# A change to a kernel

A Trainium2 kernel in raw Bass. Each change is traced through the code before it is run; then its result is given, and at the end why.

## The inputs

From the reference program:

~~~python
kernel_name = 'mk_vit_tower_d1_tok_img256_r4_4801e3'
~~~

The reference program's inputs, by name, type and shape:

~~~text
x: float32 [4, 1, 224, 224]
L0_tok_pe_w: float32 [64, 1, 4, 4]
L0_tok_pe_b: float32 [64]
L0_tok_pe_ng: float32 [64]
L0_tok_pe_nb: float32 [64]
L0_tok_n1g: float32 [2, 64]
L0_tok_n1b: float32 [2, 64]
L0_tok_qkv_w: float32 [2, 192, 64]
L0_tok_qkv_b: float32 [2, 192]
L0_tok_rpb: float32 [2, 169, 8]
L0_tok_proj_w: float32 [2, 64, 64]
L0_tok_proj_b: float32 [2, 64]
L0_tok_n2g: float32 [2, 64]
L0_tok_n2b: float32 [2, 64]
L0_tok_w1: float32 [2, 256, 64]
L0_tok_b1: float32 [2, 256]
L0_tok_w2: float32 [2, 64, 256]
L0_tok_b2: float32 [2, 64]
L0_attn_ln1_g: float32 [64]
L0_attn_ln1_b: float32 [64]
L0_attn_qkv_w: float32 [64, 192]
L0_attn_qkv_b: float32 [192]
L0_attn_bias_table: float32 [1023]
L0_attn_scale: float32 []
L0_attn_proj_w: float32 [64, 64]
L0_attn_proj_b: float32 [64]
L0_attn_ln2_g: float32 [64]
L0_attn_ln2_b: float32 [64]
L0_ffn_gamma: float32 [64]
L0_ffn_beta: float32 [64]
L0_ffn_Wr: float32 [64, 8]
L0_ffn_br: float32 [8]
L0_ffn_W1: float32 [8, 64, 128]
L0_ffn_b1: float32 [8, 128]
L0_ffn_W2: float32 [8, 128, 64]
L0_ffn_b2: float32 [8, 64]
~~~

## The kernel

This version passes the check below. Parts that the changes do not touch are left out, as marked.

~~~python
import concourse.bass as bass
from concourse import mybir
from contextlib import ExitStack
F32 = mybir.dt.float32
BF16 = mybir.dt.bfloat16
U32 = mybir.dt.uint32
ALU = mybir.AluOpType
ACT = mybir.ActivationFunctionType
AX = mybir.AxisListType.X
B, HW, C = 4, 56, 64
PAIRS = B // 2
TP = 2 * HW
GW = 8
GROUPS = HW // GW
HALF = GW // 2 * TP
WS, NH, HD = 7, 8, 8
WN = WS * WS
NW = HW // WS
SHIFT = WS // 2
SCALE = HD ** -0.5
SLOT = 64
# ... lines 22 to 29 left out
AK = 96
E, HID = 8, 128
# ... lines 32 to 45 left out
SIGNALS = {
# ... lines 47 to 90 left out
    "outputs_ready": "TensorE: a chunk's outputs",
    "outputs_staged": "GpSimd: a group's outputs are in the projection's buffer",
    "patchT_ready": "VectorE: transposed patches are in SBUF",
# ... lines 94 to 100 stand in the diff
    "qk_ready": "TensorE: a chunk's queries and keys",
    "queries_evacuated": "ScalarE: a chunk's queries are in SBUF",
    "queries_split": "VectorE: a query tile's low part",
# ... lines 104 to 128 left out
def build(nc, img, out, d):
    d["dens"] = nc.dram_tensor("dens", (B * N,), F32).ap()
    ctx = ExitStack()
    with ctx:
        def sb(name, shape, dt=F32):
            return ctx.enter_context(nc.sbuf_tensor(name, shape, dt))
# ... lines 135 to 137 left out
            def at(self, n):
                return n + self.past
        on = {name: Signal(name) for name in (*LOADS, *SIGNALS)}
        def ended(**counts):
            for name, n in counts.items():
                on[name].past += n
# ... lines 144 to 149 left out
        ident = sb("ident", [128, 128])
# ... lines 151 to 157 left out
        bank = [ctx.enter_context(nc.psum_tensor(f"bank{i}", [128, 512], F32)) for i in range(8)]
        def col(name, p0=0, p1=C):
            return cols[p0:p1, COLS.index(name):COLS.index(name) + 1]
# ... lines 161 to 200 left out
            e.wait_ge(on["evacuated"].sem, on["evacuated"].at(2 * n))
# ... lines 202 to 225 left out
        with ExitStack() as part:
# ... lines 227 to 243 left out
                    e.memset(neghalf[:], -0.5).then_inc(on["cleared"].sem, 1)
                    e.memset(px[:, :, :, 4 * HW:], 0.0).then_inc(on["cleared"].sem, 1)
                    e.memset(xr[:, PAIRS * HW:, :], 0.0).then_inc(on["cleared"].sem, 1)
                    e.wait_ge(on["cleared"].sem, on["cleared"].at(3))
                    def body(n, p, w, p1, w1):
                        norm_gpsimd(e, n)
                        e.wait_ge(on["normalised"].sem, on["normalised"].at(n + 1))
                        e.tensor_tensor(gained[:], normed[:, p], row("peg"), ALU.mult).then_inc(on["gain_applied"].sem, 1)
                        e.wait_ge(on["gain_applied"].sem, on["gain_applied"].at(n + 1))
                        e.tensor_tensor(group(p, w), gained[:], row("pen"), ALU.add).then_inc(on["embedded"].sem, 1)
                        e.wait_ge(on["embedded"].sem, on["embedded"].at(n + 1))
# ... lines 255 to 259 left out
                    e.wait_ge(on["cleared"].sem, on["cleared"].at(3))
# ... lines 261 to 291 left out
                    def body(n, p, w, p1, w1):
                        e.wait_ge(on["conv_biased"].sem, on["conv_biased"].at(n))
                        convolve(n + 1, p1)
                    loop_groups(e, body)
            G = PAIRS * GROUPS
# ... lines 297 to 300 left out
        def swin_block(l):
            shift = SHIFT * l
            with ExitStack() as part:
                def psb(name, shape, dt=F32):
                    return part.enter_context(nc.sbuf_tensor(f"{name}_{l}", shape, dt))
                yo = psb("yo", [128, B, YW, YH])
                ywin = psb("ywin", [C + 1, 2, NW, SLOT])
                qwin = psb("qwin", [C + WN, 2, NW, SLOT])
# ... lines 309 to 339 stand in the diff
                    @block.vector
                    def _(e):
                        norm_centre(e, group(0, 0), 0, 0)
                        def body(n, p, w, p1, w1):
                            norm_variance(e, n)
                            e.nop(nofuse=True)
                            norm_centre(e, group(p1, w1), p1, n + 1)
                            norm_scale(e, p, n, freed=(on["transposed"], 2 * n))
# ... lines 348 to 352 left out
                    def _(e):
                        e.wait_ge(on["cleared"].sem, on["cleared"].at(6))
                        norm_scalar(e, 0, 0)
                        def body(n, p, w, p1, w1):
                            norm_scalar(e, p1, n + 1)
                            for half in range(2):
                                e.wait_ge(on["transposed"].sem, on["transposed"].at(2 * n + half + 1))
                                e.nop(nofuse=True)
                                e.activation(yo[0:C, 2 * p:2 * p + 2, bass.ds(w + 4 * half, 4), 0:HW]
                                                  .rearrange("c b w h -> c w b h"),
                                                  bank[half][0:C, 0:HALF].rearrange("c (w b h) -> c w b h", w=4, b=2),
# ... lines 364 to 370 stand in the diff
                            to = kbd[C:C + WN, k, s]
                            m = (2 if w_edge else 0) if s == NW - 1 else 1 if w_edge else None
# ... lines 373 to 391 left out
                def windows(w_from, w_to):
                    chunks, pairs = (w_to - w_from) * B, (w_to - w_from) * B * 4
                    def tokens(b, w):
                        return yo[:, b, bass.ds(WS * w + shift, WS), shift:shift + HW].rearrange("c w (s r) -> c s w r", r=WS)
                    def slots(ap):
# ... lines 397 to 434 stand in the diff
                                    last = e.matmul(S[g % 2][64 * a:64 * a + 64, 0:NH * WN], qwin[:, k, s],
# ... lines 436 to 450 stand in the diff
                                        s = 2 * g + a
                                        last = e.matmul(O[32 * hp:32 * hp + 32, s * SLOT:(s + 1) * SLOT], vbd[:, k, s, hp],
                                                        pT[:, g % 2, 128 * hp + 64 * a:128 * hp + 64 * a + 64],
# ... lines 454 to 478 stand in the diff
                            e.nop(nofuse=True).then_inc(on["probs_evacuated"].sem, 2)
                            def head(n, b, w, k):
                                e.wait_ge(on["qk_ready"].sem, on["qk_ready"].at(n + 1))
                                e.activation(qwin[0:C, k].rearrange("c s t -> c (s t)"), QK[0:C, :], ACT.Identity,
                                                  scale=SCALE, bias=qbias[:, l:l + 1]).then_inc(on["queries_evacuated"].sem, 1)
                                e.wait_ge(on["keys_by_head"].sem, on["keys_by_head"].at(n))
                                e.activation(ksb[:].rearrange("c s t -> c (s t)"), QK[C:128, :], ACT.Identity,
# ... lines 486 to 514 stand in the diff
                            def shift_scores(n, g):
                                e.wait_ge(on["scores_ready"].sem, on["scores_ready"].at(4 * n + g + 1))
# ... lines 517 to 541 stand in the diff
                        @block.vector
                        def _(e):
                            bias_rows(e, True)
                            e.wait_ge(on["bias_set"].sem, on["bias_set"].at(2 * NW))
# ... lines 546 to 560 left out
                            e.wait_ge(on["outputs_evacuated"].sem, on["outputs_evacuated"].at(n))
# ... lines 562 to 566 left out
                            last.then_inc(on["outputs_ready"].sem, 1)
                            e.wait_ge(on["outputs_evacuated"].sem, on["outputs_evacuated"].at(n + 1))
# ... lines 569 to 575 left out
                        def body(n, p, w, p1, w1):
                            e.wait_ge(on["outputs_ready"].sem, on["outputs_ready"].at(n + 1))
                            e.copy(ysb[0:C, p], bank[2 * p][0:C, 0:HALF])
                            e.copy(ysb[C:, p], bank[2 * p + 1][0:C, 0:HALF]).then_inc(on["outputs_evacuated"].sem, 1)
# ... lines 580 to 582 left out
                        def body(n, p, w, p1, w1):
                            e.wait_ge(on["projected"].sem, on["projected"].at(n + 1))
                            e.nop(nofuse=True)
                            halves = group(p, w).rearrange("t (h w) c -> t h w c", h=2)
                            e.tensor_tensor(halves, halves, bank[4 + p][0:TP, :].rearrange("t (w h c) -> t h w c", h=2, c=C),
                                            ALU.add).then_inc(on["residual_added"].sem, 1)
                        loop_groups(e, body)
                G = 2 * GROUPS
                ended(outputs_ready=G, outputs_evacuated=G, projected=G, residual_added=G)
            with ExitStack() as part:
                def psb(name, shape, dt=F32):
                    return part.enter_context(nc.sbuf_tensor(f"{name}_{l}", shape, dt))
                y = psb("mlp_in", [AK, GW, TP])
                hid = psb("mlp_hid", [128, 2, GW, TP])
                ysb = psb("mlp_out", [128, HALF])
                w1, w2 = psb("w1", [AK, 2 * HID]), psb("w2", [128, 2, C])
# ... lines 599 to 601 left out
                        e.dma_start(w1[:], d["w1"][:, l]).then_inc(on["mlp_weights_loaded"].sem, 16)
# ... lines 603 to 606 left out
                        e.memset(y[C:AK], 0.0).then_inc(on["cleared"].sem, 1)
                        e.wait_ge(on["cleared"].sem, on["cleared"].at(1))
# ... lines 609 to 612 left out
                        def body(n, p, w, p1, w1_):
                            norm_squares(e, p, n + 2)
                            norm_gpsimd(e, n + 2)
# ... lines 616 to 631 left out
                        def evacuate_tokens(n):
                            for half in range(2):
                                e.wait_ge(on["transposed"].sem, on["transposed"].at(2 * n + half + 1))
                                e.activation(y[0:C, 4 * half:4 * half + 4].rearrange("c w t -> c (w t)"), bank[half][0:C, 0:HALF],
                                                  ACT.Identity, scale=col(f"n2g{l}"), bias=col(f"n2b{l}")).then_inc(on["evacuated"].sem, 1)
# ... lines 637 to 644 left out
                        def body(n, p, w, p1, w1_):
                            evacuate_tokens(n + 1)
                            e.wait_ge(on["outputs_ready"].sem, on["outputs_ready"].at(n + 1))
                            e.activation(ysb[:], bank[6][:, 0:HALF], ACT.Identity, bias=col(f"b2{l}", 0, 128)
                                         ).then_inc(on["outputs_evacuated"].sem, 1)
                            gelus(n + 1)
# ... lines 651 to 656 left out
                                e.wait_ge(on["evacuated"].sem, on["evacuated"].at(2 * n + half + 1))
# ... lines 658 to 662 left out
                        e.wait_ge(on["cleared"].sem, on["cleared"].at(1))
# ... lines 664 to 668 left out
                            e.wait_ge(on["outputs_evacuated"].sem, on["outputs_evacuated"].at(n))
# ... lines 670 to 674 left out
                            last.then_inc(on["outputs_ready"].sem, 1)
                            hidden(n + 1)
                            e.wait_ge(on["outputs_evacuated"].sem, on["outputs_evacuated"].at(n + 1))
# ... lines 678 to 682 left out
                G = 2 * GROUPS
# ... lines 684 to 688 left out
        with ExitStack() as part:
            def psb(name, shape, dt=F32):
                return part.enter_context(nc.sbuf_tensor(name, shape, dt))
# ... lines 692 to 720 left out
                        e.dma_start(to[:], bass.AP(src.tensor, 0, [[1, TP], [1, to.shape[1]]])).then_inc(on["tables_loaded"].sem, 16)
                    e.dma_start(flip[:], d["flip"]).then_inc(on["tables_loaded"].sem, 16)
                    e.wait_ge(on["tables_loaded"].sem, on["tables_loaded"].at(16 * 9))
# ... lines 724 to 727 left out
                        e.memset(a, v).then_inc(on["cleared"].sem, 1)
                        e.wait_ge(on["cleared"].sem, on["cleared"].at(i + 1))
# ... lines 730 to 734 left out
                        e.tensor_scalar(t[:, at], bank[2 + i % 2][0:TP, 0:at.stop - at.start], col("last", 0, TP), None,
                                             ALU.subtract).then_inc(on["bias_set"].sem, 1)
                    norm_centre(e, group(0, 0), 0, 0)
                    def body(n, p, w, p1, w1):
                        norm_variance(e, n, weight=1 + EPS, extra=EPS ** 2)
                        e.nop(nofuse=True)
                        norm_centre(e, group(p1, w1), p1, n + 1)
                        norm_scale(e, p, n, freed=(on["transposed"], 2 * n))
# ... lines 743 to 746 left out
                    e.wait_ge(on["tables_loaded"].sem, on["tables_loaded"].at(16 * 9))
# ... lines 748 to 766 left out
            S, M, X, O = bank[0:4], bank[4:6], bank[6], bank[7]
# ... lines 768 to 792 left out
                            e.wait_ge(on["denominators_read"].sem, on["denominators_read"].at(b * QT + q + 1))
# ... lines 794 to 804 left out
                        e.wait_ge(on["denominators_ready"].sem, on["denominators_ready"].at(Q))
# ... lines 806 to 837 left out
                                e.wait_ge(on["keys_evacuated"].sem, on["keys_evacuated"].at(QT * b + t - 3))
# ... lines 839 to 851 left out
                            last.then_inc(on["values_ready"].sem, 1)
                            if g == 0:
                                e.wait_ge(on["denominators_read"].sem, on["denominators_read"].at(b * QT))
                                query(b, 0, b * QT)
                        e.wait_ge(on["keys_evacuated"].sem, on["keys_evacuated"].at(QT * b + QT))
# ... lines 857 to 862 left out
                    def scores(U, t):
                        e.wait_ge(on["attn_exponentials"].sem, on["attn_exponentials"].at(U + t + 1))
                        e.matmul(S[t % 4][0:TP, 0:HALF], kst[:, TP * t:TP * (t + 1)], qst[:], start=True, stop=True
                                 ).then_inc(on["attn_scored"].sem, 1)
# ... lines 867 to 872 left out
                        last.then_inc(on["denominators_ready"].sem, 1)
# ... lines 874 to 903 left out
                                    e.wait_ge(on["denominators_read"].sem, on["denominators_read"].at(Q))
# ... lines 905 to 919 left out
                        e.wait_ge(on["denominators_ready"].sem, on["denominators_ready"].at(Q + 1))
                        e.wait_ge(on["row_free"].sem, on["row_free"].at(Q))
                        e.copy(denrow[:], X[0:1, 0:HALF]).then_inc(on["denominators_read"].sem, 1)
# ... lines 923 to 933 left out
                                e.wait_ge(on["values_ready"].sem, on["values_ready"].at(4 * b + t - 2))
# ... lines 935 to 979 left out
                        e.tensor_reduce(out=rmx[:], in_=tmx[:], axis=AX, op=ALU.max).then_inc(on["maxima_ready"].sem, 1)
                        e.wait_ge(on["maxima_ready"].sem, on["maxima_ready"].at(Q + 1))
# ... lines 982 to 986 left out
                        e.wait_ge(on["values_ready"].sem, on["values_ready"].at(4 * b))
# ... lines 988 to 993 left out
                                                   ).then_inc(on["keys_evacuated"].sem, 1)
# ... lines 995 to 1014 left out
                                e.wait_ge(on["denominators_ready"].sem, on["denominators_ready"].at(Q))
# ... lines 1016 to 1039 left out
            ended(tokens_staged=B, values_ready=4 * B, values_evacuated=4 * B, keys_ready=Q, keys_evacuated=Q, keys_rounded=Q,
                  query_ready=Q, query_rounded=Q, queries_split=Q, tile_scored=u, tile_maximum=u + 2, tile_biased=12 * late,
                  maxima_ready=Q, row_maximum=Q, maximum_moved=Q, maximum_set=Q, query_set=Q, attn_scored=u,
# ... lines 1043 to 1048 left out
            rden = psb("attn_rden", [TP, PAIRS * HW])
            gained = psb("attn_gained", [TP, GW, C])
            with nc.Block() as block:
# ... lines 1052 to 1057 left out
                                        ).then_inc(on["tables_loaded"].sem, 16)
# ... lines 1059 to 1061 left out
                        e.wait_ge(on["outputs_evacuated"].sem, on["outputs_evacuated"].at(n))
# ... lines 1063 to 1067 left out
                        last.then_inc(on["outputs_ready"].sem, 1)
                        e.wait_ge(on["outputs_evacuated"].sem, on["outputs_evacuated"].at(n + 1))
                        e.wait_ge(on["outputs_normalised"].sem, on["outputs_normalised"].at(n))
# ... lines 1071 to 1076 left out
                    def body(n, p, w, p1, w1):
                        e.wait_ge(on["outputs_ready"].sem, on["outputs_ready"].at(n + 1))
                        e.copy(ysb[0:C, p], bank[2 * p][0:C, 0:HALF])
                        e.copy(ysb[C:, p], bank[2 * p + 1][0:C, 0:HALF]).then_inc(on["outputs_evacuated"].sem, 1)
                        norm_scalar(e, p, n)
# ... lines 1082 to 1084 left out
                    e.wait_ge(on["tables_loaded"].sem, on["tables_loaded"].at(16 * B))
# ... lines 1086 to 1095 left out
                                        .broadcast_to([TP, 2, 4, C]), ALU.mult).then_inc(on["outputs_normalised"].sem, 1)
# ... lines 1097 to 1101 left out
                    def body(n, p, w, p1, w1):
                        norm_variance(e, n)
                        if p1 is not None:
                            take(n + 1, p1, w1)
                        norm_scale(e, p, n, freed=(on["gain_applied"], n))
                    loop_but_last(e, body)
                @block.gpsimd
                def _(e):
                    def body(n, p, w, p1, w1):
# ... lines 1111 to 1117 left out
                        e.tensor_tensor(group(p, w), group(p, w), gained[:], ALU.add).then_inc(on["residual_added"].sem, 1)
                        e.wait_ge(on["residual_added"].sem, on["residual_added"].at(n + 1))
                    loop_groups(e, body)
            G = 2 * GROUPS
            norm_ended(G, G)
            ended(outputs_ready=G, outputs_evacuated=G, gain_applied=G, output_ready=G, residual_added=G, projected=G,
                  tables_loaded=16 * B, weights_scaled=2, outputs_normalised=G, projection_biased=G)
        with ExitStack() as part:
            def psb(name, shape, dt=F32):
# ... lines 1127 to 1133 stand in the diff
            atf = psb("atf", [TP, GW, 2])
            lead, tanh = psb("lead", [TP, GW]), psb("tanh", [TP, GW])
            share = psb("share", [TP, 2, GW])
            one = psb("one", [TP, 2, GW, E])
            gate = psb("gate", [TP, 2, GW, E])
            ysb = psb("ysb", [128, 2, E // 2, HALF])
# ... lines 1140 to 1145 stand in the diff
                def _(e):
                    for to, src in ((wr, d["wr"]), (ew1, d["ew1"]), (ew2, d["ew2"]),
                                    (eb2, d["eb2"]),
                                    (number, d["number"].unsqueeze(0).broadcast_to([TP, E]))):
                        e.dma_start(to[:], src).then_inc(on["tables_loaded"].sem, 16)
                    e.wait_ge(on["tables_loaded"].sem, on["tables_loaded"].at(16 * 5))
# ... lines 1152 to 1159 left out
                    def body(n, p, w, p1, w1):
                        norm_squares(e, p1, n + 1)
                        norm_gpsimd(e, n + 1)
                        e.wait_ge(on["mixed"].sem, on["mixed"].at(GW * (n + 1)))
                        e.nop(nofuse=True)
                        e.tensor_tensor(group(p, w), group(p, w), mix[:, p], ALU.add).then_inc(on["residual_added"].sem, 1)
                    loop_groups(e, body)
                @block.vector
                def _(e):
# ... lines 1169 to 1171 left out
                    def body(n, p, w, p1, w1):
# ... lines 1173 to 1213 left out
                        for x in range(GW):
# ... lines 1215 to 1217 left out
                            e.tensor_reduce(out=mix[:, p, x], in_=yw[:, x % 2].rearrange("t (e c) -> t c e", e=E), axis=AX,
                                                 op=ALU.add).then_inc(on["mixed"].sem, 1)
                    loop_groups(e, body)
# ... lines 1221 to 1257 stand in the diff
                        e.wait_ge(on["expert_gelu"].sem, on["expert_gelu"].at(2 * E * n + 2 * k + 4))
                        e.wait_ge(on["outputs_evacuated"].sem, on["outputs_evacuated"].at(E * n + k))
# ... lines 1260 to 1262 left out
                        last.then_inc(on["outputs_ready"].sem, 1)
                    def by_token(n, x):
                        e.wait_ge(on["outputs_evacuated"].sem, on["outputs_evacuated"].at(E * n + (4 if x < 4 else 8)))
                        e.wait_ge(on["expert_weighted"].sem, on["expert_weighted"].at(GW * n + x + 1))
                        for j in range(E // 2):
# ... lines 1268 to 1290 stand in the diff
            ended(tables_loaded=16 * 5, ones_set=2, transposed=2 * G + 2, evacuated=2 * G + 2)
        with nc.Block() as block:
# ... lines 1293 to 1299 left out
def layouts(i):
    import numpy as np
    t = {k: np.asarray(v) for k, v in i.items()}
    T = lambda k: t["L0_tok_" + k]
# ... lines 1304 to 1329 left out
    c, r = np.divmod(np.arange(WN), WS)
    rel = (r[:, None] - r[None, :] + WS - 1) * (2 * WS - 1) + c[:, None] - c[None, :] + WS - 1
# ... lines 1332 to 1341 stand in the diff
        heads[HD * h:HD * (h + 1), h] = 1
    vmask[0:64, 0:8] = 1
    vmask[64:128, 8:16] = 1
# ... lines 1345 to 1347 left out
    x = {"cols": cols, "rows": rows, "ident": np.eye(128, dtype=f), "pew": pew.reshape(128, GW * C),
         "wqk": T("qkv_w")[:, 0:2 * C].transpose(2, 0, 1), "wv": wv, "pw": pw.reshape(128, BLOCKS, C),
# ... lines 1350 to 1356 stand in the diff
         "ext": ext, "flip": np.eye(TP, dtype=f)[::-1], "bias2": np.stack([A("qkv_b")[C:2 * C], A("qkv_b")[0:C]], 1), "extq": extq, "number": np.arange(E, dtype=f)}
    return x
# ... lines 1359 to 1369 left out
~~~

## The check

Each version is built for the chip and then run in the instruction-level simulator with its race detector on. The run must end, and the outputs must be finite and agree with the reference within bounds. A version can fail by a data race, a semaphore race, a deadlock, NaN or inf, wrong values, a read of memory that it has not written, or a refusal by the build. The simulator fills memory that was never written with NaN and refuses most reads of bytes that still belong to an earlier tile. The race detector takes semaphore waits and drains, with what follows from them, as order. Queue order serves between TensorE's matmuls and transposes, except in the row-tile case below; on another engine it does not order a compute instruction's write after an earlier compute instruction's read, whatever the distance. It also counts as data races, when nothing orders them, two engines on one PSUM bank and 32-partition quadrant, reads included; two matmuls from different row tiles of one tiling mode into one bank and quadrant; and two Pool instructions in which different Q7 cores both read or both write the same 16 partitions, the cores being counted from each operand's start partition. A wait on an engine's compute instruction covers its earlier compute instructions. Most reads of SBUF or PSUM bytes last written under another tensor's name are refused, padding included.

## Change 1, to the kernel above

~~~diff
--- before.py
+++ after.py
@@ -94,7 +94,10 @@
     "patches_ready": "VectorE: a group's pixels by patch",
     "patches_transposed": "TensorE: a group's patches, transposed",
     "probs_evacuated": "ScalarE: transposed exponentials are in SBUF",
-    "probs_transposed": "TensorE: exponentials, transposed",
+    "exponentials_summed": "VectorE: their sums for a pair of windows",
+    "sums_inverted": "VectorE: the sums' reciprocals",
+    "probs_normalised": "VectorE: a pair of windows' softmax",
+    "probs_transposed": "TensorE: the softmax, transposed",
     "projected": "TensorE: a group's projection",
     "projection_biased": "VectorE: a group's projection with its bias",
     "qbias_ready": "VectorE: the scaled query biases",
@@ -309,31 +312,30 @@
                 ksb = psb("ksb", [C, NW, SLOT])
                 kbd = psb("kbd", [C + WN, 2, NW, NH, WN])
                 vbd = psb("vbd", [128, 2, NW, HP, 32])
-                P = psb("P", [128, 2, NH, SLOT])
+                P = psb("P", [128, 4, NH, SLOT])
                 pT = psb("pT", [128, 2, 512])
                 mx = psb("mx", [128, 2, NH])
-                osb = psb("osb", [128, 512])
-                rden = psb("rden", [128, 512])
-                sel, heads, vmask = psb("sel", [128, 128]), psb("heads", [C, NH]), psb("vmask", [128, 16])
+                total = psb("total", [128, 2, 2, NH])
+                heads, vmask = psb("heads", [C, NH]), psb("vmask", [128, 16])
                 rpb = psb("rpb", [C + WN, NH, WN])
                 masks = psb("masks", [C + WN, 3, WN])
                 with nc.Block() as block:
                     @block.sync
                     def _(e):
-                        for to, src in ((sel[:], d["sel"]), (heads[:], d["heads"]), (vmask[:], d["vmask"]),
+                        for to, src in ((heads[:], d["heads"]), (vmask[:], d["vmask"]),
                                         (rpb[C:C + WN], d["rpb"][:, l]), (masks[C:C + WN], d["masks"])):
                             e.dma_start(to, src).then_inc(on["tables_loaded"].sem, 16)
                         for k in range(2):
                             for s in range(NW):
                                 e.dma_start(qwin[C:C + WN, k, s, 0:WN], d["ident"][0:WN, 0:WN]).then_inc(on["tables_loaded"].sem, 16)
-                        e.wait_ge(on["tables_loaded"].sem, on["tables_loaded"].at(16 * (5 + 2 * NW)))
+                        e.wait_ge(on["tables_loaded"].sem, on["tables_loaded"].at(16 * (4 + 2 * NW)))
                     @block.gpsimd
                     def _(e):
                         for i, a in enumerate((ywin[0:C], qwin[:, :, :, WN:], P[:], vbd[:], yo[0:C, :, HW:, :],
                                                yo[0:C, :, 0:HW, HW:])):
                             e.memset(a, 0.0).then_inc(on["cleared"].sem, 1)
                             e.wait_ge(on["cleared"].sem, on["cleared"].at(i + 1))
-                        for i, a in enumerate((ywin[C:C + 1], vbd[0:C, :, :, :, 16:17], vbd[C:128, :, :, :, 17:18])):
+                        for i, a in enumerate((ywin[C:C + 1], vbd[0:C, :, :, :, 16:17])):
                             e.memset(a, 1.0).then_inc(on["ones_set"].sem, 1)
                             e.wait_ge(on["ones_set"].sem, on["ones_set"].at(i + 1))
                         loop_groups(e, lambda n, p, w, p1, w1: norm_gpsimd(e, n))
@@ -364,7 +366,7 @@
                                                   ACT.Identity, scale=col(f"n1g{l}"), bias=col(f"n1b{l}")).then_inc(on["evacuated"].sem, 1)
                         loop_groups(e, body)
                 norm_ended(2 * GROUPS, 2 * GROUPS + 1)
-                ended(transposed=4 * GROUPS, evacuated=4 * GROUPS, tables_loaded=16 * (5 + 2 * NW), cleared=6, ones_set=3)
+                ended(transposed=4 * GROUPS, evacuated=4 * GROUPS, tables_loaded=16 * (4 + 2 * NW), cleared=6, ones_set=2)
                 def bias_rows(e, w_edge):
                     for k in range(2):
                         for s in range(NW):
@@ -397,38 +399,49 @@
                         return ap[:, :, 0:WN].rearrange("c s (w r) -> c s w r", w=WS)
                     def loop_chunks(e, head, main):
                         head(0, 0, w_from, 0)
+                        head(1, 1, w_from, 1)
+                        main(None)
                         with e.Fori(w_from, w_to) as i:
                             for b in range(B):
                                 n = (i - w_from) * B + b
-                                main(n, b, i, b % 2, lambda: head(n + 1, (b + 1) % B, i + (b + 1) // B, (b + 1) % 2))
-                    QK, V, S, T, O, D = bank[0], bank[1], (bank[2], bank[3]), (bank[4], bank[5]), bank[6], bank[7]
+                                main((n, b, i, b % 2), (n + 2, (b + 2) % B, i + (b + 2) // B, b % 2))
+                    QK, V, S, T, O = bank[0], bank[1], (bank[2], bank[3]), (bank[4], bank[5]), bank[6]
                     with nc.Block() as block:
                         @block.gpsimd
                         def _(e):
                             def head(n, b, w, k):
-                                e.wait_ge(on["keys_evacuated"].sem, on["keys_evacuated"].at(n))
+                                if not isinstance(n, int):
+                                    e.wait_ge(on["values_ready"].sem, on["values_ready"].at(n - 1))
                                 e.nop(nofuse=True)
                                 e.tensor_copy(slots(ywin[0:C, k]), tokens(b, w)[0:C]).then_inc(on["windows_staged"].sem, 1)
                                 e.wait_ge(on["keys_evacuated"].sem, on["keys_evacuated"].at(n + 1))
                                 e.tensor_tensor(kbd[0:C, k], ksb[:, :, 0:WN].unsqueeze(2).broadcast_to([C, NW, NH, WN]),
                                                      heads[:].unsqueeze(1).unsqueeze(3).broadcast_to([C, NW, NH, WN]),
                                                      ALU.mult).then_inc(on["keys_by_head"].sem, 1)
-                            loop_chunks(e, head, lambda n, b, w, k, ahead: ahead())
+                            def main(now, then=None):
+                                if now:
+                                    head(*then)
+                            loop_chunks(e, head, main)
                         @block.tensor
                         def _(e):
-                            e.nop(nofuse=True).then_inc(on["probs_transposed"].sem, 1)
-                            def head(n, b, w, k):
+                            e.nop(nofuse=True).then_inc(on["probs_transposed"].sem, 4)
+                            def head_keys(n, b, w, k):
                                 e.wait_ge(on["windows_staged"].sem, on["windows_staged"].at(n + 1))
                                 e.wait_ge(on["keys_evacuated"].sem, on["keys_evacuated"].at(n))
                                 e.matmul(QK[:, :], wqk[:, l], ywin[0:C, k].rearrange("c s t -> c (s t)"),
                                               start=True, stop=True).then_inc(on["qk_ready"].sem, 1)
+                            def head_values(n, b, w, k):
                                 e.wait_ge(on["values_by_head"].sem, on["values_by_head"].at(n))
                                 for s in range(NW):
                                     for half in range(2):
                                         last = e.matmul(V[64 * half:64 * half + 64, s * C:(s + 1) * C], ywin[:, k, s],
                                                         wv[:, l], start=True, stop=True)
                                 last.then_inc(on["values_ready"].sem, 1)
+                            def head(*chunk):
+                                head_keys(*chunk)
+                                head_values(*chunk)
                             def scores(n, g, k):
+                                e.wait_ge(on["keys_by_head"].sem, on["keys_by_head"].at(n + 1))
                                 e.wait_ge(on["shifted"].sem, on["shifted"].at(4 * n + g + 1))
                                 for a in range(2):
                                     s = 2 * g + a
@@ -436,15 +449,16 @@
                                                     kbd[:, k, s].rearrange("c h t -> c (h t)"), start=True, stop=True)
                                 last.then_inc(on["scores_ready"].sem, 1)
                             def transposes(n, g):
-                                e.wait_ge(on["exponentials_ready"].sem, on["exponentials_ready"].at(4 * n + g + 1))
+                                e.wait_ge(on["probs_normalised"].sem, on["probs_normalised"].at(4 * n + g + 1))
                                 e.wait_ge(on["probs_evacuated"].sem, on["probs_evacuated"].at(4 * n + g + 1))
                                 for hp in range(HP):
                                     last = e.transpose(T[g % 2][:, 128 * hp:128 * hp + 128],
-                                                       P[:, g % 2, 2 * hp:2 * hp + 2].rearrange("q h t -> q (h t)"), ident[:])
+                                                       P[:, g, 2 * hp:2 * hp + 2].rearrange("q h t -> q (h t)"), ident[:])
                                 last.then_inc(on["probs_transposed"].sem, 1)
                             def weighted(n, g, k):
                                 e.wait_ge(on["probs_evacuated"].sem, on["probs_evacuated"].at(4 * n + g + 3))
                                 if g == 0:
+                                    e.wait_ge(on["values_by_head"].sem, on["values_by_head"].at(n + 1))
                                     e.wait_ge(on["outputs_evacuated"].sem, on["outputs_evacuated"].at(n))
                                 for a in range(2):
                                     for hp in range(HP):
@@ -454,25 +468,26 @@
                                                         start=True, stop=True)
                                 if g == 3:
                                     last.then_inc(on["outputs_ready"].sem, 1)
-                            def main(n, b, w, k, ahead):
-                                e.wait_ge(on["keys_by_head"].sem, on["keys_by_head"].at(n + 1))
-                                scores(n, 0, k)
-                                ahead()
-                                scores(n, 1, k)
+                            def main(now, then=None):
+                                if not now:
+                                    scores(0, 0, 0)
+                                    scores(0, 1, 0)
+                                    return
+                                n, b, w, k = now
+                                scores(n, 2, k)
                                 transposes(n, 0)
-                                scores(n, 2, k)
-                                e.wait_ge(on["values_by_head"].sem, on["values_by_head"].at(n + 1))
+                                scores(n, 3, k)
                                 weighted(n, 0, k)
                                 transposes(n, 1)
-                                scores(n, 3, k)
+                                head_keys(*then)
+                                scores(n + 1, 0, 1 - k)
                                 weighted(n, 1, k)
                                 transposes(n, 2)
+                                scores(n + 1, 1, 1 - k)
                                 weighted(n, 2, k)
                                 transposes(n, 3)
+                                head_values(*then)
                                 weighted(n, 3, k)
-                                e.wait_ge(on["outputs_evacuated"].sem, on["outputs_evacuated"].at(n + 1))
-                                e.wait_ge(on["denominators_read"].sem, on["denominators_read"].at(n))
-                                e.matmul(D[:, :], sel[:], osb[:], start=True, stop=True).then_inc(on["denominators_ready"].sem, 1)
                             loop_chunks(e, head, main)
                         @block.scalar
                         def _(e):
@@ -486,29 +501,36 @@
                                                   bias=col(f"kb{l}")).then_inc(on["keys_evacuated"].sem, 1)
                             def exponentials(n, g):
                                 e.wait_ge(on["shifted"].sem, on["shifted"].at(4 * n + g + 3))
-                                e.activation(P[:, g % 2, :, 0:WN], P[:, g % 2, :, 0:WN], ACT.Exp).then_inc(on["exponentials_ready"].sem, 1)
+                                e.activation(P[:, g, :, 0:WN], P[:, g, :, 0:WN], ACT.Exp).then_inc(on["exponentials_ready"].sem, 1)
                             def evacuate(n, g):
-                                e.wait_ge(on["probs_transposed"].sem, on["probs_transposed"].at(4 * n + g + 2))
+                                e.wait_ge(on["probs_transposed"].sem, on["probs_transposed"].at(4 * n + g + 5))
                                 e.copy(pT[:, g % 2], T[g % 2][:, :]).then_inc(on["probs_evacuated"].sem, 1)
-                            def main(n, b, w, k, ahead):
-                                exponentials(n, 0)
-                                ahead()
-                                exponentials(n, 1)
+                            def main(now, then=None):
+                                if not now:
+                                    exponentials(0, 0)
+                                    exponentials(0, 1)
+                                    return
+                                n, b, w, k = now
+                                exponentials(n, 2)
                                 evacuate(n, 0)
-                                exponentials(n, 2)
+                                exponentials(n, 3)
                                 evacuate(n, 1)
-                                exponentials(n, 3)
+                                head(*then)
+                                exponentials(n + 1, 0)
                                 evacuate(n, 2)
+                                exponentials(n + 1, 1)
                                 evacuate(n, 3)
                                 e.wait_ge(on["outputs_ready"].sem, on["outputs_ready"].at(n + 1))
-                                e.wait_ge(on["outputs_normalised"].sem, on["outputs_normalised"].at(n))
-                                e.copy(osb[:], O[:, :]).then_inc(on["outputs_evacuated"].sem, 1)
+                                e.nop(nofuse=True)
+                                e.copy(tokens(b, w), slots(O[:].rearrange("c (s t) -> c s t", s=NW))).then_inc(on["outputs_evacuated"].sem, 1)
                             loop_chunks(e, head, main)
                         @block.vector
                         def _(e):
                             e.nop(nofuse=True).then_inc(on["shifted"].sem, 2)
                             def head(n, b, w, k):
                                 e.wait_ge(on["values_ready"].sem, on["values_ready"].at(n + 1))
+                                if not isinstance(n, int):
+                                    e.wait_ge(on["outputs_ready"].sem, on["outputs_ready"].at(n - 1))
                                 e.tensor_tensor(vbd[:, k, :, :, 0:16].rearrange("t s h c -> t (s h) c"),
                                                      V[:, :].rearrange("t (x c) -> t x c", c=16),
                                                      vmask[:].unsqueeze(1).broadcast_to([128, NW * HP, 16]), ALU.mult).then_inc(on["values_by_head"].sem, 1)
@@ -517,25 +539,40 @@
                                 sc = S[g % 2][:, 0:NH * WN].rearrange("q (h t) -> q h t", h=NH)
                                 e.tensor_reduce(out=mx[:, g % 2], in_=sc, axis=AX, op=ALU.max).then_inc(on["maxima_ready"].sem, 1)
                                 e.wait_ge(on["maxima_ready"].sem, on["maxima_ready"].at(4 * n + g + 1))
-                                e.wait_ge(on["probs_transposed"].sem, on["probs_transposed"].at(4 * n + g))
-                                e.tensor_tensor(P[:, g % 2, :, 0:WN], sc,
+                                e.wait_ge(on["probs_transposed"].sem, on["probs_transposed"].at(4 * n + g + 1))
+                                e.tensor_tensor(P[:, g, :, 0:WN], sc,
                                                      mx[:, g % 2].unsqueeze(2).broadcast_to([128, NH, WN]), ALU.subtract).then_inc(on["shifted"].sem, 1)
-                            def main(n, b, w, k, ahead):
-                                shift_scores(n, 0)
-                                ahead()
-                                for g in range(1, 4):
-                                    shift_scores(n, g)
-                                e.wait_ge(on["denominators_ready"].sem, on["denominators_ready"].at(n + 1))
-                                e.reciprocal(rden[:], D[:, :]).then_inc(on["denominators_read"].sem, 1)
-                                e.wait_ge(on["denominators_read"].sem, on["denominators_read"].at(n + 1))
-                                e.tensor_tensor(tokens(b, w), slots(osb[:].rearrange("c (s t) -> c s t", s=NW)),
-                                                     slots(rden[:].rearrange("c (s t) -> c s t", s=NW)), ALU.mult).then_inc(on["outputs_normalised"].sem, 1)
+                            def normalise(n, g):
+                                v = 4 * n + g
+                                e.wait_ge(on["exponentials_ready"].sem, on["exponentials_ready"].at(v + 1))
+                                e.tensor_reduce(out=total[:, g % 2, 0], in_=P[:, g, :, 0:WN], axis=AX, op=ALU.add).then_inc(on["exponentials_summed"].sem, 1)
+                                e.wait_ge(on["exponentials_summed"].sem, on["exponentials_summed"].at(v + 1))
+                                e.reciprocal(total[:, g % 2, 1], total[:, g % 2, 0]).then_inc(on["sums_inverted"].sem, 1)
+                                e.wait_ge(on["sums_inverted"].sem, on["sums_inverted"].at(v + 1))
+                                e.tensor_tensor(P[:, g, :, 0:WN], P[:, g, :, 0:WN],
+                                                total[:, g % 2, 1].unsqueeze(2).broadcast_to([128, NH, WN]), ALU.mult).then_inc(on["probs_normalised"].sem, 1)
+                            def main(now, then=None):
+                                if not now:
+                                    shift_scores(0, 0)
+                                    shift_scores(0, 1)
+                                    normalise(0, 0)
+                                    return
+                                n, b, w, k = now
+                                shift_scores(n, 2)
+                                normalise(n, 1)
+                                shift_scores(n, 3)
+                                normalise(n, 2)
+                                shift_scores(n + 1, 0)
+                                normalise(n, 3)
+                                shift_scores(n + 1, 1)
+                                normalise(n + 1, 0)
+                                head(*then)
                             loop_chunks(e, head, main)
-                    h, g = chunks + 1, pairs
+                    h, g = chunks + 2, pairs
                     ended(windows_staged=h, keys_evacuated=h, keys_by_head=h, qk_ready=h, values_ready=h, values_by_head=h,
-                          queries_evacuated=h, shifted=g + 2, scores_ready=g, exponentials_ready=g, probs_evacuated=g + 2,
-                          probs_transposed=g + 1, maxima_ready=g, outputs_evacuated=chunks, outputs_ready=chunks,
-                          denominators_ready=chunks, denominators_read=chunks, outputs_normalised=chunks)
+                          queries_evacuated=h, shifted=g + 4, scores_ready=g + 2, exponentials_ready=g + 2, probs_evacuated=g + 2,
+                          probs_transposed=g + 4, maxima_ready=g + 2, outputs_evacuated=chunks, outputs_ready=chunks,
+                          exponentials_summed=g + 1, sums_inverted=g + 1, probs_normalised=g + 1)
                 windows(0, NW - 1 if shift else NW)
                 if shift:
                     with nc.Block() as block:
@@ -1127,7 +1164,7 @@
                 return part.enter_context(nc.sbuf_tensor(name, shape, dt))
             wr, ew1, ew2 = psb("wr", [AK, E]), psb("ew1", [AK, E, HID]), psb("ew2", [HID, E, C])
             eb2, number = psb("eb2", [128, E // 2]), psb("number", [TP, E])
-            xn = psb("xn", [AK, GW, TP])
+            xn = psb("xn", [AK, 2, GW, TP])
             hid = psb("ehid", [HID, 2, E, HALF])
             lg, top = psb("lg", [TP, GW, E]), psb("top", [TP, GW, E])
             at = psb("at", [TP, GW, E], U32)
@@ -1140,6 +1177,8 @@
             yw = psb("yw", [TP, 2, E * C])
             mix = psb("mix", [TP, 2, GW, C])
             STEPS = 8
+            HEAD = 4
+            NEXT_AT = 13
             TANH_AT = 5
             with nc.Block() as block:
                 @block.sync
@@ -1221,37 +1260,46 @@
                 @block.scalar
                 def _(e):
                     e.nop(nofuse=True).then_inc(on["expert_gelu"].sem, 2)
-                    def evacuate_tokens(n):
+                    def evacuate_tokens(n, p):
                         for half in range(2):
                             e.wait_ge(on["transposed"].sem, on["transposed"].at(2 * n + half + 1))
-                            e.activation(xn[0:C, 4 * half:4 * half + 4].rearrange("c w t -> c (w t)"), bank[half][0:C, 0:HALF],
+                            e.activation(xn[0:C, p, 4 * half:4 * half + 4].rearrange("c w t -> c (w t)"), bank[half][0:C, 0:HALF],
                                               ACT.Identity, scale=col("fg"), bias=col("fb")).then_inc(on["evacuated"].sem, 1)
                     def evacuate_outputs(n, k):
                         e.wait_ge(on["outputs_ready"].sem, on["outputs_ready"].at(E * n + k + 1))
                         e.activation(ysb[:, k // 4, k % 4], bank[5][:, 0:HALF], ACT.Identity, bias=eb2[:, k % 4:k % 4 + 1]
                                      ).then_inc(on["outputs_evacuated"].sem, 1)
-                    evacuate_tokens(0)
+                    def gelu(n, i):
+                        e.wait_ge(on["expert_hidden"].sem, on["expert_hidden"].at(2 * E * n + i + 1))
+                        e.activation(hid[:, i // E, i % E], bank[3 + i % 2][:, 0:HALF], ACT.Gelu,
+                                          bias=col(f"eb{i % E}", 0, 128)).then_inc(on["expert_gelu"].sem, 1)
+                    evacuate_tokens(0, 0)
+                    for i in range(HEAD):
+                        gelu(0, i)
                     def body(n, p, w, p1, w1):
-                        for i in range(2 * E):
-                            e.wait_ge(on["expert_hidden"].sem, on["expert_hidden"].at(2 * E * n + i + 1))
-                            e.activation(hid[:, i // E, i % E], bank[3 + i % 2][:, 0:HALF], ACT.Gelu,
-                                              bias=col(f"eb{i % E}", 0, 128)).then_inc(on["expert_gelu"].sem, 1)
-                            if i >= 3 and i % 2:
+                        for i in range(HEAD, 2 * E):
+                            gelu(n, i)
+                            if i == HEAD:
+                                evacuate_outputs(n, 0)
+                            if i % 2:
                                 evacuate_outputs(n, (i - 3) // 2)
                             if i == TANH_AT:
                                 e.wait_ge(on["lead_ready"].sem, on["lead_ready"].at(n + 1))
                                 e.activation(tanh[:], lead[:], ACT.Tanh, scale=0.5).then_inc(on["tanh_ready"].sem, 1)
-                        evacuate_tokens(n + 1)
+                            if i == NEXT_AT + 1:
+                                evacuate_tokens(n + 1, p1)
                         evacuate_outputs(n, E - 1)
+                        for i in range(HEAD):
+                            gelu(n + 1, i)
                     loop_groups(e, body)
                 @block.tensor
                 def _(e):
                     e.wait_ge(on["tables_loaded"].sem, on["tables_loaded"].at(16 * 5))
                     e.wait_ge(on["ones_set"].sem, on["ones_set"].at(2))
-                    def hidden(n, i):
+                    def hidden(n, p, i):
                         half, x = divmod(i, E)
                         e.wait_ge(on["expert_gelu"].sem, on["expert_gelu"].at(2 * E * n + i + 1))
-                        e.matmul(bank[3 + i % 2][:, 0:HALF], ew1[:, x], xn[:, 4 * half:4 * half + 4].rearrange("c w t -> c (w t)"),
+                        e.matmul(bank[3 + i % 2][:, 0:HALF], ew1[:, x], xn[:, p, 4 * half:4 * half + 4].rearrange("c w t -> c (w t)"),
                                  start=True, stop=True).then_inc(on["expert_hidden"].sem, 1)
                     def outputs(n, k):
                         half, j = divmod(k, E // 2)
@@ -1268,23 +1316,38 @@
                             last = e.transpose(bank[6 + x % 2][0:TP, 128 * j:128 * (j + 1)],
                                                ysb[:, x // 4, j, TP * (x % 4):TP * (x % 4 + 1)], ident[:])
                         last.then_inc(on["experts_done"].sem, 1)
-                    transpose_group(e, 0, 0)
-                    def body(n, p, w, p1, w1):
-                        e.wait_ge(on["evacuated"].sem, on["evacuated"].at(2 * n + 2))
+                    def logits(n, p):
                         e.wait_ge(on["lead_ready"].sem, on["lead_ready"].at(n))
                         for x in range(GW):
-                            last = e.matmul(bank[2][0:TP, E * x:E * (x + 1)], xn[:, x], wr[:], start=True, stop=True)
+                            last = e.matmul(bank[2][0:TP, E * x:E * (x + 1)], xn[:, p, x], wr[:], start=True, stop=True)
                         last.then_inc(on["gate_scored"].sem, 1)
-                        for i in range(2 * E):
-                            hidden(n, i)
-                            if i >= 3 and i % 2:
+                    transpose_group(e, 0, 0)
+                    e.wait_ge(on["evacuated"].sem, on["evacuated"].at(2))
+                    logits(0, 0)
+                    for i in range(HEAD):
+                        hidden(0, 0, i)
+                    def body(n, p, w, p1, w1):
+                        for i in range(HEAD, 2 * E):
+                            hidden(n, p, i)
+                            if i == HEAD:
+                                outputs(n, 0)
+                            if i % 2:
                                 outputs(n, (i - 3) // 2)
                             if i >= 12:
                                 by_token(n, i - 12)
-                        transpose_group(e, p1, n + 1)
+                            if i == NEXT_AT:
+                                transpose_group(e, p1, n + 1)
+                        e.wait_ge(on["evacuated"].sem, on["evacuated"].at(2 * n + 4))
+                        hidden(n + 1, p1, 0)
                         outputs(n, E - 1)
-                        for x in range(4, GW):
-                            by_token(n, x)
+                        hidden(n + 1, p1, 1)
+                        by_token(n, 4)
+                        hidden(n + 1, p1, 2)
+                        by_token(n, 5)
+                        logits(n + 1, p1)
+                        by_token(n, 6)
+                        hidden(n + 1, p1, 3)
+                        by_token(n, 7)
                     loop_groups(e, body)
             G = 2 * GROUPS
             norm_ended(G + 1, G + 1)
@@ -1332,10 +1395,6 @@
     edge = lambda x: (x >= WS - SHIFT).astype(int)
     masks = np.stack([np.where(g[:, None] != g[None, :], f(-100), f(0))
                       for g in (edge(r), edge(c), 2 * edge(r) + edge(c))], 1)
-    sel = np.zeros((128, 128), f)
-    for q in range(128):
-        hp, j = divmod(q, 32)
-        sel[32 * hp + (17 if 8 <= j < 16 or j == 17 else 16), q] = 1
     heads = np.zeros((C, NH), f)
     vmask = np.zeros((128, 16), f)
     for h in range(NH):
@@ -1350,7 +1409,7 @@
          "w1": np.concatenate([T("w1").transpose(2, 0, 1), np.zeros((AK - C, BLOCKS, 2 * HID), f)], 0), "w2": T("w2").transpose(2, 0, 1).reshape(2, 128, BLOCKS, C).transpose(1, 2, 0, 3),
          "awq": A("qkv_w")[:, 0:C], "awk": A("qkv_w")[:, C:2 * C],
          "awv": np.concatenate([A("qkv_w")[:, 2 * C:], A("qkv_b")[2 * C:][None]], 0), "awp": np.concatenate([A("proj_w")] * 2, 0),
-         "rpb": T("rpb")[:, rel].transpose(1, 0, 3, 2), "masks": masks, "sel": sel, "heads": heads, "vmask": vmask,
+         "rpb": T("rpb")[:, rel].transpose(1, 0, 3, 2), "masks": masks, "heads": heads, "vmask": vmask,
          "wr": np.concatenate([FF("Wr"), FF("br")[None], np.zeros((AK - C - 1, E), f)], 0),
          "ew1": np.concatenate([FF("W1").transpose(1, 0, 2), np.zeros((AK - C, E, HID), f)], 0),
          "ew2": FF("W2").transpose(1, 0, 2), "eb2": FF("b2").reshape(E // 2, 128).T,
~~~

### Trace

1. Hunks in order.
- SIGNALS gains `exponentials_summed`, `sums_inverted`, `probs_normalised`.
- Swin tiles: `P` grows from 2 to 4 slots, `total` is new, and `osb`, `rden`, `sel` go. Table DMAs drop from 5 to 4 and ones memsets from 3 to 2, with `ended` to match.
- `loop_chunks` runs two heads ahead and adds a `main(None)` prologue. Bank 7 (`D`) is dropped.
- GpSimd: the `ywin` guard moves to `values_ready`.
- TensorE: `head` is split, the order is new, and `probs_transposed` starts at 4.
- ScalarE: `P[:, g]`, and `O` is copied straight into `yo`.
- VectorE: `normalise` is new and `head` gains an `outputs_ready` wait. `ended` counts change.
- Experts: `xn` gets two slots. Four hiddens and gelus and the logits of the next group are moved ahead. The transpose moves to i=13.
- Layouts: `sel` is removed.

2. Tables. The sync list holds heads, vmask, rpb and masks (4), plus 16 identity loads. The wait is `16 * (4 + 2 * NW)` = 320 and `ended` says the same. Ones memsets number two, with `ones_set=2`. The counts agree.

3. Does removing the denominators keep the arithmetic? Rows of `P` are divided by their sum before the transpose. `vbd[0:C,...,16:17]` = 1 makes row 32hp+16 of O the sum of one head's normalised row, which is 1. The old quotient was also 1 there. Row 17 used to be 1 and is now 0. The weights of row 17 are in omitted layout lines. Row 16 still carries a one in every head pair. Pad keys of `P` stay 0 from the memset over all four slots. Pad queries have a sum of at least 1, since the maximum was subtracted, so no zero is inverted.

4. `P` slots, with v=4n+g. `shift_scores` waits for `probs_transposed` v+1. With 4 initial, that is v-3 transposes, so transpose v-4 has finished and slot g is free. v=0 needs 1 (have 4); v=4 needs 5, which is transpose 0. `evacuate` waits v+5 = 4+(v+1), its own transpose. `transposes` waits for `probs_evacuated` v+1 = 2+(v-1), so T's bank is free. `weighted` waits v+3 = 2+(v+1). All hold.

5. Same-engine overwrites on VectorE, where queue order is no help. `mx[g%2]` at v was read by the subtraction v-2. `scores_ready` v+1 follows the TensorE wait `shifted` v+1 = 2+(v-1), so that subtraction is complete. `total[:, g%2, 0]` was read by reciprocal v-2, which was awaited through `sums_inverted`. Is `total[:, g%2, 1]` free when reciprocal v writes it? Its reader is multiply v-2, whose `probs_normalised` VectorE never awaits directly. The queue order is shift v, normalise v-1, shift v+1, normalise v, and normalise v-2 precedes shift v. `exponentials_ready` v+1 follows exponential v, which waited on `shifted` v+3, shift v itself. That wait covers the earlier multiply v-2, and the path is complete.

6. `normalise` in place: the reduce reads `P[:, g]`, the sum wait closes that read before the multiply writes, and the transpose waits for `probs_normalised` v+1.

7. Head buffers. `ywin[k]` for chunk n is rewritten after `values_ready` n-1, which is V of n-2; its QK matmul is earlier on TensorE. `qwin[k]` and `kbd[k]` for n were read by scores(n-2, 3). Their writers follow `qk_ready` n+1, from `head_keys` n, which sits after scores(n-2, 3) in the body. `ksb` is guarded by `keys_by_head` n. `vbd[k]` was last read by weighted(n-2, 3), and `outputs_ready` n-1 covers it. Chunks 0 and 1 skip that wait and have no earlier reader in their block.

8. `pT[g%2]`: evacuate v follows transposes v, which is issued after weighted v-2 in every pair, including transposes(n+1,0) after weighted(n,3). MATMULs complete in program order per the Trainium skill's TensorE page. Bank 1 is guarded by `values_by_head` n, bank 0 by `keys_evacuated` n, bank 6 by `outputs_evacuated` n. Each PSUM bank has its reader finished before the next write.

9. `yo`: ScalarE writes tokens(b,w) after `outputs_ready` n+1, which descends from `windows_staged` n+1, so GpSimd's read is done. Head n+2 reads another image, or strip w+1; different bytes. Past the end, strip w_to is read for images 0 and 1 instead of image 0 only. The padding memset covers all images on 0:C. The ScalarE operand starts at partition 0, is fp32, and has three free dims: legal.

10. Deadlock in windows. Prologue: QK(0), V(0), QK(1) after staging 1, V(1) after `values_by_head` 1, scores 0 and 1. VectorE does shift 0 and 1, then normalise 0; ScalarE exponentials 0 and 1. Middle trip: scores(n,2) waits shift(n,0), already done. `head_keys` n+2 needs staging n+2, which needs V(n), done. scores(n+1,0) needs kbd n+1, done a trip ago. exponential(n+1,0) precedes evacuate(n,2); shift(n+1,0) needs transposes(n,0). shift(n+1,1) needs transposes(n,1), which needs normalise(n,1), earlier in the queue. `head_values` n+2 needs the VectorE head n+1, from the previous trip. VectorE's last wait, `outputs_ready` n+1, needs evacuate(n,3), whose inputs all precede. No cycle appears.

11. End counts: heads chunks+2; shifted pairs+2+2 = g+4; scores, maxima and exponentials g+2; normalise 1+4·chunks = g+1; transposed 4+g; evacuated 2+g. All match `ended`, so the second `windows` call starts level.

12. Experts. hidden(n,i) waits 2En+i+1 = 2 initial plus gelu i-2. Outputs: k=0 at i=4, 1 at 5, ..., 6 at 15, then 7, and ScalarE matches. At n+1 the lookahead hidden 0 waits gelu(n,14). Is `hid[0, 0..3]` overwritten early? Gelu(n+1,0) follows hidden(n+1,0), issued after outputs(n,6), while half 0 was read by outputs 0 to 3: closed. `ysb` for n+1 is written after outputs(n+1,0), which follows by_token(n,7).

13. `xn[p1]` is written after transposes n+1 at i=13, later than group n-1's hiddens and logits. `evacuated` 2n+4 covers both halves before hidden(n+1,0) and logits(n+1). ScalarE evacuates at i=14, and TensorE has issued the transpose and hidden 14 by then. The last trip's extra group has tokens through 2G+2. Bank 2 is rewritten after `lead_ready` n+1, as the logits of n are consumed.

14. Does the earlier transpose hang on VectorE's normalisation? Its place lies in omitted lines. The transpose formerly stood before by_token 4 to 7, so it could not depend on finishing the mix. At i=13 by_token 0 and 1 come first, and the printed mix loop has little room for a norm. The `xn` memsets are omitted too; a slice by partition covers both slots. `xn` grows by 3.5 KiB, a small amount.

15. Weighing: the printed lines close every examined reuse. The riskiest new access is the rewrite of `total[:, g % 2, 1]`, closed by `exponentials_ready` at v+1 through `shifted`. Residual risk lies in omitted lines of the expert VectorE body and the projection layout. The forecast is a pass.

Verdict before the run: it passes the check (chance of passing: 83 in 100).

### Result

The version failed with a data race.

~~~text
RaceCondition: Single-core race (core 0)
READ(vbd_1) without proper synchronization with prior op WRITE(vbd_1) which is DVE instruction #1784, but this READ is only synchronized with DVE instructions through #1780.
Prior Instruction I-4578 : DVE TensorTensor wait:S[values_ready]>=68 out=[dt.float32@vbd_1_set:[[2048, 128], [32, 32], [1, 16]]] in=[dt.float32@bank1_set:[[512, 128], [1, 512]], dt.float32@vmask_1_set:[[16, 128], [0, 32], [1, 16]]] op=AluOpType.mult  update:S[values_by_head]++1
Current Instruction I-4087 :  PE Matmult wait:S[probs_evacuated]>=251 out=[dt.float32@bank6_set+384:[[512, 32], [1, 64]]] in=[dt.float32@pT_1_set+512:[[1024, 128], [1, 64]], dt.float32@vbd_1_set+768:[[2048, 128], [1, 32]]] start_tensor_calc=True stop_tensor_calc=True tile_size=(128, 32) tile_position=(0, 0) 
~~~

## Trying a fix

The read is `weighted(0, 3)` on `vbd[0]`; the prior write is VectorE's `head` for chunk 2. Both numbers fit the last-strip block `windows(NW - 1, NW)`, if earlier phases likely left one extra count. The read is ordered only through shift(1,1), #1780, via `exponentials` and `evacuate(0, 3)`. `normalise(1, 0)` is #1781 to #1783 and `head` #1784. `values_ready` admits it because `head_values` is issued before `weighted(0, 3)`. The added `if not isinstance(n, int):` means chunks 0 and 1, but a one-trip `Fori` likely yields a plain int, so chunk 2 skips `outputs_ready` too. The repair tried exempts only n below 2, keeping the intended wait; for chunks 0 and 1 that wait would ask for counts belonging to no chunk of their own block. GpSimd's `ywin` guard has the same slip.

~~~diff
--- before.py
+++ after.py
@@ -411,5 +411,5 @@
                         def _(e):
                             def head(n, b, w, k):
-                                if not isinstance(n, int):
+                                if not isinstance(n, int) or n >= 2:
                                     e.wait_ge(on["values_ready"].sem, on["values_ready"].at(n - 1))
                                 e.nop(nofuse=True)
@@ -530,5 +530,5 @@
                             def head(n, b, w, k):
                                 e.wait_ge(on["values_ready"].sem, on["values_ready"].at(n + 1))
-                                if not isinstance(n, int):
+                                if not isinstance(n, int) or n >= 2:
                                     e.wait_ge(on["outputs_ready"].sem, on["outputs_ready"].at(n - 1))
                                 e.tensor_tensor(vbd[:, k, :, :, 0:16].rearrange("t s h c -> t (s h) c"),
~~~

Chunk 2 now waits for the outputs of chunk 0, so `weighted(0, 3)` has finished reading `vbd[0]`; chunks 3 to 5 follow alike. The awaited matmuls need only VectorE work queued before that `head`, so no cycle arises, and no count or space changes. Loops with a register index are untouched. The remaining risk is a second fault hidden behind this one, chiefly in the experts part, where the earlier transpose meets left-out VectorE lines. Chance of passing: 77 in 100.

The patched version passed the check.

The pass bears out that the last strip's index is an integer, since the patched condition differs only for integer n of 2 or more; no chip ran it. The patch cures the race. VectorE gives up rewriting `vbd` for a later chunk while that buffer's last outputs are computed. GpSimd's restored wait adds no needed order, and no run tested it alone. The one extra count stays a guess at left-out lines.

## Why change 1 failed

The deciding rule is the check's: only waits and drains, with what follows from them, order two engines. Where both access the same bytes and at least one writes, such an order must stand between the two accesses. The Trainium skill's overview calls unsynced concurrent access a real hazard, so a chip could compute wrong outputs (not run).

In the earlier kernel, the head came after `shift_scores(n, 0)`, whose scores followed the previous chunk's last `weighted` on TensorE.

The trace in hindsight. Step 7 failed where it said of `vbd[k]` that "`outputs_ready` n-1 covers it". In the last strip chunks 2 to 5 skip that wait. The sentence after it, on chunks 0 and 1, is true of those two chunks, but they are not the only ones that skip the wait. The condition printed is `isinstance(n, int)`, not `n < 2`. The trace assumed that the two were equal and never evaluated `n` for a call covering one strip. The `shift` argument, `NW - 1`, and the `if shift:` after it pointed to such a call.

Step 10 counted the same wait as VectorE's last in every trip, which is untrue of the last strip, though its finding of no deadlock stands. In step 15, "the printed lines close every examined reuse" was therefore false, and the step named the wrong access as riskiest.

The GpSimd guard is skipped by the same test, but order survives there: before `head(2)`, GpSimd waits for `keys_evacuated` of chunk 1, which follows QK(1) and hence V(0) on TensorE. The counts in steps 4, 5 and 11 hold on recount.

To carry over. When a buffer guard is skipped by the type of a loop index, evaluate that test for a one-trip loop as well as for the prologue. Then find the buffer's last reader relative to the wait that remains.
